# A change to a kernel

A Trainium2 kernel in raw Bass. Each change is traced through the code before it is run; then its result is given, and at the end why.

## The inputs

From the reference program:

~~~python
kernel_name = 'mk_gnn_resnorm_d2_gnn_r8_830ef0'
~~~

The reference program's inputs, by name, type and shape:

~~~text
x: float32 [6250, 64]
src: int32 [200000]
dst: int32 [200000]
edge_type_5: int32 [200000]
edge_weight: float32 [200000]
edge_weight_n2: float32 [200000]
L0_gnn_W0: float32 [5, 64, 64]
L0_gnn_Al0: float32 [5, 64, 64]
L0_gnn_Ar0: float32 [5, 64, 64]
L0_gnn_W1: float32 [5, 64, 64]
L0_gnn_Al1: float32 [5, 64, 64]
L0_gnn_Ar1: float32 [5, 64, 64]
L0_gnn_Wres: float32 [64, 64]
L0_gnn_bres: float32 [64]
L1_gnn_W: float32 [64, 64]
L1_gnn_b: float32 [64]
L1_gnn_deg_coeff: float32 [2]
L1_gnn_coeff_param: float32 [3]
L1_gnn_scale_param: float32 [1]
~~~

## The kernel

This version passes the check below. Parts that the changes do not touch are left out, as marked.

~~~python
from contextlib import ExitStack, contextmanager
import concourse.bass as bass
from concourse import mybir
F32 = mybir.dt.float32
I32 = mybir.dt.int32
ALU = mybir.AluOpType
ACT = mybir.ActivationFunctionType
AX = mybir.AxisListType
DVE, POOL, SP = mybir.EngineType.DVE, mybir.EngineType.Pool, mybir.EngineType.SP
P = 128
F = 64
T = 5
# ... lines 13 to 18 left out
NT = -(-NODES // P)
NPAD = NT * P
# ... lines 21 to 31 left out
STRIP = P
TWIN = 8
GROUPS = ROWS // 2
NGPAD = NPAD + P
# ... lines 36 to 39 left out
SB = 448
NSB = NPAD // SB
PAIRS = GROUPS // 2
# ... lines 43 to 45 left out
CH = 7
# ... lines 47 to 51 left out
def take(eng, sem, n=1):
    eng.wait_ge(sem, n).then_inc(sem, -n)
def build(nc, A, out):
    ctx = ExitStack()
    with ctx:
        scopes = []
        def sem(name, keep=False):
            if keep or not scopes:
                return ctx.enter_context(nc.semaphore(name))
            s = nc.alloc_semaphore(name)
            scopes[-1].append(s)
            return s
# ... lines 64 to 77 left out
        def sb(name, shape, dt=F32, c=ctx):
            return c.enter_context(nc.sbuf_tensor(name, shape, dt))
# ... lines 80 to 86 left out
        x_sb = sb("x_sb", [P, NT, F])
        sums_t = sb("sums_t", [P, NPAD + WIN])
        feat = sums_t[0:F, :]
        skip = sb("skip", [P, NT, F])
# ... lines 91 to 97 left out
        coeff = sb("coeff", [P, 8])
# ... lines 99 to 111 left out
        def chunks(eng, ahead, work):
            ahead(0, 0)
            with eng.Fori(0, NCH // 2) as i:
# ... lines 115 to 120 left out
        with scope() as s1, nc.Block() as block:
# ... lines 122 to 124 left out
            z, lg = (buf.ap().rearrange("p i f -> p (i f)")[:, 0:ROWLEN] for buf in (acc, skip))
            first = sb("first", [P, 2], I32, s1)
# ... lines 127 to 131 left out
            al, ar, wt = ([buf.ap().rearrange("p i f -> p (i f)")[0:F, ROWLEN + k * T * F:ROWLEN + (k + 1) * T * F].rearrange("k (t n) -> k t n", t=T) for k in ks]
                          for buf, ks in ((acc, (0, 1)), (acc, (2, 3)), (skip, (0, 1))))
# ... lines 134 to 150 left out
            def _(sp):
                sp.wait_ge(s_pad, 6)
                sp.dma_start(x_sb[:, 0:NT - 1, :], A["x"][0:(NT - 1) * P, :].rearrange("(i p) f -> p i f", p=P)).then_inc(s_x, 16)
                sp.dma_start(x_sb[0:LAST, NT - 1, :], A["x"][(NT - 1) * P:NODES, :]).then_inc(s_x, 16)
# ... lines 155 to 159 left out
                sp.dma_start(first[0:ROWS - 2, 1:2], A["dst"][0:full].rearrange("(g n) -> g n", n=2 * ROWLEN)[:, 0:1]
                             .rearrange("g (a o) -> g a o", a=1).to_broadcast([GROUPS - 1, 2, 1])).then_inc(s_first, 16)
                sp.dma_start(first[ROWS - 2:ROWS, 1:2], A["dst"][full:full + 1].partition_broadcast(2)).then_inc(s_first, 16)
                sp.wait_ge(s_off, 1)
                sp.dma_start(offs_d.ap(), off_i[0:ROWS, :]).then_inc(s_offd, 16)
                sp.dma_start(firsts_d.ap(), first[0:ROWS, :]).then_inc(s_offd, 16)
# ... lines 166 to 191 left out
            def _(act):
# ... lines 193 to 204 left out
                for l in range(2):
                    act.wait_ge(s_wt, l + 1)
                    act.activation(wt[l][:, :, :], ps_w[l][0:F, 0:T * F].rearrange("k (t n) -> k t n", t=T), ACT.Copy).then_inc(s_wtc, 1)
# ... lines 208 to 212 left out
                def copy(i, q):
                    act.activation(xs[q][:, :].rearrange("p (c f) -> p c f", f=F), x_sb[:, bass.ds(i * CH, CH), :], ACT.Copy).then_inc(s_xs, 1)
                def keep(i, q):
                    take(act, s_xturned)
                    for k, m in ((0, 4), (1, CH - 4)):
                        last = act.activation(feat[:, bass.ds(i * (CH * P) + k * 4 * P, m * P)], ps_turn[q][0:F, k * 512:k * 512 + m * P], ACT.Copy)
# ... lines 219 to 227 left out
                for q in range(2):
                    act.sem_inc(s_turn_free[q], 1)
                with act.Fori(0, JT // 2) as i:
                    for q in range(2):
                        take(act, s_turn_free[q])
                        act.activation(turn[0:ROWS, q, :, :], row[0:ROWS, :, bass.ds(i * (2 * P) + q * P, P)], ACT.Copy).then_inc(s_turn_in[q], 1)
            @block.vector
            def _(dve):
# ... lines 236 to 241 left out
                dve.memset(x_sb[:, NT - 1, :], 0.0).then_inc(s_pad, 1)
# ... lines 243 to 250 left out
                for l in range(2):
                    link(dve.tensor_tensor(al[l][:, :, :], al[l][:, :, :], ar[l][:, :, :], ALU.add))
                link(dve.tensor_reduce(asum[0][:, :, :], al[0].rearrange("k t (h d) -> k t h d", h=HEADS), AX.X, ALU.add))
                dve.tensor_reduce(asum[1][:, :], al[1][:, :, :], AX.X, ALU.add).then_inc(s_asum, 1)
# ... lines 255 to 257 left out
                dve.scalar_tensor_tensor(csm[:, 4:5], cin[:, 3:4], -1.0, cin[:, 3:4], ALU.mult, ALU.max).then_inc(s_csm, 1)
                dve.wait_ge(a, 3)
                link(dve.reciprocal(csm[:, 7:8], csm[:, 3:4]))
                link(dve.tensor_scalar(coeff[:, 0:3], csm[:, 0:3], csm[:, 7:8], None, ALU.mult))
                link(dve.scalar_tensor_tensor(coeff[:, 3:4], cin[:, 3:4], 0.0, csm[:, 6:7], ALU.max, ALU.add))
                link(dve.tensor_tensor(coeff[:, 4:5], coeff[:, 0:1], coeff[:, 1:2], ALU.subtract))
                link(dve.tensor_tensor(coeff[:, 5:6], coeff[:, 0:1], coeff[:, 1:2], ALU.min))
                link(dve.tensor_scalar(coeff[:, 6:7], coeff[:, 4:5], 0.0, 2.0, ALU.is_ge, ALU.mult))
                link(dve.tensor_scalar(coeff[:, 6:7], coeff[:, 6:7], -1.0, None, ALU.add))
                link(dve.tensor_tensor(coeff[:, 5:6], coeff[:, 5:6], coeff[:, 6:7], ALU.mult))
                link(dve.tensor_tensor(coeff[:, 7:8], coeff[:, 2:3], coeff[:, 3:4], ALU.mult))
# ... lines 269 to 272 left out
                link(dve.tensor_scalar(z[R, :], base, deg[R, 0:1], deg[R, 1:2], ALU.mult, ALU.add))
                dve.scalar_tensor_tensor(lg[R, :], z[R, :], -1.0, z[R, :], ALU.mult, ALU.max).then_inc(s_z, 1)
                link(dve.tensor_copy(first[R, 0:1], raw_d[R, 0:1]))
                link(dve.tensor_copy(first_f[R, :], first[R, :]))
                link(dve.tensor_scalar(off_f[R, 0, :], raw_d[R, :].rearrange("p (j q) -> p j q", q=P)[:, :, 0], first_f[R, 1:2], float(STRIP - TWIN), ALU.subtract, ALU.min))
                link(dve.tensor_scalar(off_f[R, 1, :], off_f[R, 0, :], first_f[R, 1:2], None, ALU.add))
                link(dve.memset(off_i[:, :], 0))
                dve.tensor_copy(off_i[R, :].rearrange("p (b k) -> p b k", b=2)[:, :, 0:HT], off_f[R, 0, :].rearrange("p (b k) -> p b k", b=2)).then_inc(s_off, 1)
                dve.scalar_tensor_tensor(row[R, A_IDX, :], raw_s[R, :], float(T), raw_t[R, :], ALU.mult, ALU.add)
# ... lines 282 to 293 left out
                dve.tensor_reduce(bad[R, 5:6], bad[R, 0:5], AX.X, ALU.add).then_inc(s_bad, 1)
                dve.scalar_tensor_tensor(lo, hi[R, :], float(-P), raw_s[R, :], ALU.mult, ALU.add)
                link(dve.scalar_tensor_tensor(key, hi[R, :], float(TWIN), key, ALU.mult, ALU.add))
                link(dve.tensor_tensor(base, raw_s[R, :], raw_d[R, :], ALU.not_equal))
                link(dve.tensor_tensor(base, base, row[R, A_W, :], ALU.mult))
                dve.wait_ge(s_sp, 1)
                link(dve.scalar_tensor_tensor(z[R, :], z[R, :], 0.0, lg[R, :], ALU.max, ALU.add))
                dve.tensor_tensor(base, base, z[R, :], ALU.mult).then_inc(s_rowready, 1)
# ... lines 302 to 307 left out
                for q in range(2):
                    dve.sem_inc(s_turned_free[q], 1)
                with dve.Fori(0, JT // 2) as i:
                    for q in range(2):
                        take(dve, s_turned[q])
                        dve.sem_inc(s_turn_free[q], 1)
                        for h in range(2):
                            last = dve.tensor_copy(edge.ap().rearrange("p a (r j) -> p a r j", j=JT)[:, 3 * h:3 * h + 3, 0:ROWS, bass.ds(2 * i + q, 1)].rearrange("p a r j -> p a (r j)"),
# ... lines 316 to 318 left out
            def _(pe):
# ... lines 320 to 342 left out
                with pe.Fori(0, JT // 2) as i:
# ... lines 344 to 350 left out
        def table_phase(layer):
# ... lines 352 to 354 left out
            with scope() as s2, nc.Block() as block:
# ... lines 356 to 365 left out
                def _(pool):
                    for q in range(2):
                        pool.memset(xt[q][F:P, :], 0.0).then_inc(s_zeros, 1)
                    if layer == 1:
                        pool.wait_ge(s_zeros, 2)
                        pool.tensor_tensor(x_sb[:, :, :], x_sb[:, :, :], bres[:, :].rearrange("p (o f) -> p o f", o=1).to_broadcast([P, NT, F]), ALU.add).then_inc(s_zeros, 1)
                        pool.wait_ge(s_zeros, 3)
                @block.vector
                def _(dve):
                    def inputs(i, q):
                        x = feat[:, bass.ds(i * (CH * P), CH * P)]
                        if layer == 0:
                            dve.tensor_copy(xt[q][0:F, :], x).then_inc(s_in, 1)
                        else:
                            dve.tensor_scalar(low[q][:, :], x, 0.0, None, ALU.min).then_inc(s_low, 1)
                            dve.tensor_scalar(high[q][:, :], x, 0.0, -1.0, ALU.max, ALU.add).then_inc(v, 1)
                            take(dve, v)
                            take(dve, s_exp)
                            dve.tensor_tensor(xt[q][0:F, :], low[q][:, :], high[q][:, :], ALU.add).then_inc(s_in, 1)
                    def messages(i, q):
                        take(dve, s_prod)
                        att = prod[q][:, :, T * F:T * F + natt]
                        dve.scalar_tensor_tensor(lk[q][:, :, :], att, SLOPE, att, ALU.mult, ALU.max).then_inc(s_lk, 1)
                        take(dve, s_att)
                        if layer == 1:
                            dve.tensor_scalar(lk[q][:, :, :], lk[q][:, :, :], 1.0, None, ALU.add).then_inc(v, 1)
# ... lines 392 to 395 left out
                        for c in range(CH):
# ... lines 397 to 405 left out
                            last = dve.tensor_tensor(o, h, g, ALU.mult)
# ... lines 407 to 409 left out
                def _(sp):
                    rows = tab_l[layer].ap().rearrange("(i p t) f -> p i (t f)", p=P, t=T)
                    def store(i, q):
                        take(sp, s_msg)
                        sp.sem_inc(s_prod_free, 1)
                        sp.dma_start(rows[:, bass.ds(i * CH, CH), :], msg[q][:, :, :]).then_inc(s_out[q], 16)
                    for q in range(2):
                        sp.sem_inc(s_out[q], 16)
# ... lines 418 to 430 left out
                def _(act):
# ... lines 432 to 435 left out
                    def products(i, q):
                        take(act, s_prod_free)
                        for c in range(CH):
                            take(act, s_h)
                            if layer:
                                act.activation(skip[:, bass.ds(i * CH + c, 1), :].rearrange("p c f -> p (c f)"), ps_h[c][:, T * F + natt:ncol], ACT.Copy)
                            act.activation(prod[q][:, c, :], ps_h[c][:, 0:T * F + natt], ACT.Copy).then_inc(s_prod if c == CH - 1 else s_h_free, 1)
                        take(act, s_lk)
                        act.sem_inc(s_h_free, 1)
# ... lines 445 to 448 left out
                    act.sem_inc(s_h_free, CH)
                    act.sem_inc(s_prod_free, 2)
                    chunks(act, inputs, products)
        def general_edges(n):
            with scope() as s5, nc.Block() as block:
# ... lines 454 to 461 left out
                def _(dve):
# ... lines 463 to 468 left out
                    with dve.Fori(0, JT) as i:
                        take(dve, s_out)
                        for k, arr in enumerate((A_SRC, A_DST)):
                            last = dve.tensor_copy(edge.ap().rearrange("p a (r j) -> p a r j", j=JT)[:, arr, 0:ROWS, bass.ds(i, 1)].rearrange("p r j -> p (r j)"),
# ... lines 473 to 475 left out
                def _(act):
                    act.wait_ge(s_f, 1)
                    act.sem_inc(s_back, 1)
                    with act.Fori(0, JT) as i:
                        take(act, s_back)
                        act.activation(turn[0:ROWS, :, :], rowf[0:ROWS, :, bass.ds(i * P, P)], ACT.Copy).then_inc(s_in, 1)
                @block.tensor
                def _(pe):
                    with pe.Fori(0, JT) as i:
# ... lines 485 to 501 left out
        def edge_phase(n, tabs, width, key, tables):
            ng = len(tabs)
            with scope() as s3, nc.Block() as block:
# ... lines 505 to 520 left out
                s_key, s_wm, s_sum = sem(f"s_key{n}"), sem(f"s_wm{n}"), sem(f"s_sum{n}")
# ... lines 522 to 527 left out
                def _(pool):
                    def gather(q, first=False):
                        take(pool, s_idx[q])
                        if not first:
# ... lines 532 to 536 left out
                    def scatter(q, done=None):
                        take(pool, s_out)
                        for k in range(BT):
                            if done is not None:
                                pool.wait_ge(s_add[k], done).then_inc(s_out_free[1 - q], 1)
                            pool.indirect_dma_start(tables[k].ap(), bass.IndirectOffsetOnAxis(ap=sidx[:, q, k:k + 1], axis=0),
                                                    outm[:, q, k, :], None, compute_op=ALU.add).then_inc(s_add[k], 16)
# ... lines 544 to 546 left out
                    with pool.Fori(0, NB // 2 - 1) as i:
# ... lines 548 to 558 left out
                def _(act):
                    for q in range(2):
                        act.sem_inc(s_idx_free[q], 1)
                    with act.Fori(0, NB // 2) as i:
                        for q in range(2):
                            take(act, s_idx_free[q])
                            for g in range(ng):
                                last = act.activation(idx[:, q, g, :], edge[:, tabs[g][1], bass.ds(i * (2 * BT) + q * BT, BT)], ACT.Copy)
                            last.then_inc(s_idx[q], 1)
                            act.activation(keyf[:, q, :], edge[:, key, bass.ds(i * (2 * BT) + q * BT, BT)], ACT.Copy).then_inc(s_keyf, 1)
                @block.tensor
                def _(pe):
                    pe.sem_inc(s_key_free, 1)
                    with pe.Fori(0, NB // 2) as i:
                        for q in range(2):
# ... lines 574 to 582 left out
                            last.then_inc(s_sum, 1)
                @block.vector
                def _(dve):
# ... lines 586 to 588 left out
                    for q in range(2):
                        dve.sem_inc(s_out_free[q], BT)
                    with dve.Fori(0, NB // 2) as i:
                        for q in range(2):
# ... lines 593 to 596 left out
                            dve.sem_inc(s_key_free, 1)
                            low = lower[:, :].rearrange("p (o c) -> p o c", o=1).to_broadcast([P, BT, P])
                            link(dve.tensor_tensor(before[:, :, :], same[:, :, :], low, ALU.mult))
# ... lines 600 to 602 left out
                            link(dve.tensor_tensor(dup[:, 2, :], dup[:, 1, :], dup[:, 0, :], ALU.mult))
                            take(dve, s_out_free[q], BT)
                            link(dve.tensor_tensor(sidx[:, q, :], dup[:, 2, :], keyf[:, q, :], ALU.add))
                            dve.wait_ge(s_got[q], i * (16 * BT * ng) + 16 * BT * ng).then_inc(s_idx_free[q], 1)
                            if n < 2:
                                wq = edge[:, A_W, bass.ds(at, BT)].rearrange("p (k o) -> p k o", o=1).to_broadcast([P, BT, F])
                                dve.tensor_tensor(wmsg[:, :, :], rows[:, q, 0, :, :], wq, ALU.mult).then_inc(s_wm, 1)
                            else:
                                link(dve.tensor_tensor(wmsg[:, :, :], rows[:, q, 0, :, 0:F], rows[:, q, 1, :, 0:F], ALU.mult))
                                link(dve.tensor_reduce(sc[:, 0, :], wmsg[:, :, :], AX.X, ALU.add))
                                link(dve.tensor_tensor(sc[:, 1, :], rows[:, q, 0, :, F], rows[:, q, 1, :, F], ALU.mult))
                                link(dve.tensor_scalar(sc[:, 1, :], sc[:, 1, :], EPS_SIM, None, ALU.max))
                                link(dve.reciprocal(sc[:, 2, :], sc[:, 1, :]))
                                link(dve.tensor_tensor(sc[:, 0, :], sc[:, 0, :], sc[:, 2, :], ALU.mult))
                                link(dve.tensor_scalar(sc[:, 3, :], sc[:, 0, :], 0.0, coeff[:, 0:1], ALU.max, ALU.mult))
                                link(dve.tensor_scalar(sc[:, 4, :], sc[:, 0, :], 0.0, coeff[:, 1:2], ALU.min, ALU.mult))
                                link(dve.tensor_tensor(sc[:, 3, :], sc[:, 3, :], sc[:, 4, :], ALU.add))
                                link(dve.tensor_tensor(sc[:, 5, :], sc[:, 3, :], edge[:, A_BASE, bass.ds(at, BT)], ALU.mult))
                                cq = sc[:, 5, :].rearrange("p (k o) -> p k o", o=1).to_broadcast([P, BT, F])
                                dve.tensor_tensor(wmsg[:, :, :], rows[:, q, 1, :, 0:F], cq, ALU.mult).then_inc(s_wm, 1)
                            take(dve, s_sum)
                            dve.sem_inc(s_rows_free[q], 1)
                            dve.tensor_copy(outm[:, q, :, :], ps_sum[:, :].rearrange("p (k f) -> p k f", k=BT)).then_inc(s_out, 1)
        def general_sums(n):
            with scope() as s6, nc.Block() as block:
# ... lines 628 to 636 left out
                def _(dve):
                    for k in range(BT):
                        dve.wait_ge(s_load[k % 2], 16 * (k // 2 + 1))
                        if k:
                            dve.wait_ge(s_used, k)
                            dve.tensor_tensor(acc[:, :, :], acc[:, :, :], buf[k % 2][:, :, :], ALU.add).then_inc(s_used, 1)
                        else:
                            dve.tensor_copy(acc[:, :, :], buf[0][:, :, :]).then_inc(s_used, 1)
                for other in (block.scalar, block.tensor, block.gpsimd):
                    other(lambda eng: eng.sem_inc(v, 1))
# ... lines 647 to 651 left out
        def fast_path(l):
            with scope() as s8, nc.Block() as block:
# ... lines 654 to 679 left out
                def _(pool):
                    for q in range(RB):
                        pool.sem_inc(s_rows_free[q], 1)
                    with pool.Fori(0, LOOPS) as i:
# ... lines 684 to 691 left out
                def _(act):
                    def zero(part, n):
                        return act.activation(part, zcol[:, 0:1].rearrange("p (a b) -> p a b", a=1).to_broadcast([P, n, STRIP]), ACT.Copy)
                    def pieces(k, u):
                        for piece in PER[u]:
# ... lines 697 to 700 left out
                            act.activation(turned[j][:, 0:(b - a) * P], ps_t[j][:, 0:(b - a) * P], ACT.Copy).then_inc(s_t_free, 1)
                            zero(strip[k][:, a:b, :], b - a).then_inc(s_piece, 1)
                    def indices(u, row):
                        act.activation(idx[:, u % RB, :], edge[:, A_IDX, bass.ds(row * JT, JT)], ACT.Copy).then_inc(s_idx[u % RB], 1)
                    for u in range(RB):
                        indices(u, u)
                    for j in range(2):
                        act.sem_inc(s_stored[j], 16)
# ... lines 709 to 711 left out
                    with act.Fori(0, LOOPS) as i:
# ... lines 713 to 721 left out
                def _(sp):
                    def store(slot, k):
                        for n, piece in enumerate(PIECES):
                            take(sp, s_piece)
                            if n == len(PIECES) - 1:
                                sp.sem_inc(s_zeroed[k], 1)
                            a, b = piece[0], piece[-1] + 1
                            j = side(k, piece)
                            sp.dma_start(adj.ap()[l, bass.ds(slot, 1), :, a * P:b * P].rearrange("o w n -> (o w) n"), turned[j][:, 0:(b - a) * P]).then_inc(s_stored[j], 16)
                    with sp.Fori(0, LOOPS) as i:
# ... lines 732 to 735 left out
                def _(pe):
# ... lines 737 to 748 left out
                    pe.sem_inc(s_t_free, 2)
                    with pe.Fori(0, LOOPS) as i:
# ... lines 751 to 764 left out
                def _(dve):
                    dve.memset(zcol[:, :], 0.0).then_inc(s_zc, 1)
                    dve.memset(feat[:, :], 0.0).then_inc(v_agg, 1)
                    dve.sem_inc(v, 1)
                    windows = {}
                    def per_edge(array, at, n, width):
                        return edge[:, array, bass.ds(at, n)].rearrange("p (k o) -> p k o", o=1).to_broadcast([P, n, width])
# ... lines 772 to 774 left out
                    def key(i, n):
                        at = i * (SLOTS * HT) + (n + l * (ET // 2))
                        dve.tensor_scalar(hot_key[:, n % KB, :], iota_f[:, :], edge[:, A_KEY, bass.ds(at, 1)], edge[:, A_BASE, bass.ds(at, 1)],
                                          ALU.is_equal, ALU.mult).then_inc(s_key, 1)
                    def add_sums(u):
                        take(dve, s_agg)
                        dve.sem_inc(s_rows_free[u % RB], 1)
                        take(dve, v_agg)
                        part = feat[:, bass.ds(windows[u], WIN)]
                        dve.tensor_tensor(part, part, ps_sum[u % 2][0:F, 0:WIN], ALU.add).then_inc(v_agg, 1)
# ... lines 785 to 787 left out
                    with dve.Fori(0, LOOPS) as i:
                        for u in range(SLOTS):
                            row = i * SLOTS + u
                            _, (windows[u],) = nc.values_load_multi_w_load_instructions(firsts[0:1, bass.ds(2 * row, 1)], engines=[DVE], min_val=0, max_val=NODES - 1, skip_runtime_bounds_check_because="the windows were checked")
                            e = i * (SLOTS * 8) + (u * 8 + l * ROWS * 8)
                            _, offv = nc.values_load_multi_w_load_instructions(offs[0:1, bass.ds(e, HT)], engines=[DVE], min_val=0, max_val=STRIP - TWIN, skip_runtime_bounds_check_because="the windows were checked")
# ... lines 794 to 797 left out
                            for k in range(HT):
# ... lines 799 to 801 left out
                                part = strip[st][:, :, bass.ds(offv[k], TWIN)]
                                dve.tensor_tensor(part, part, ps_b[n % KB][:, 0:NT * TWIN].rearrange("p (h w) -> p h w", w=TWIN), ALU.add).then_inc(v, 1)
# ... lines 804 to 808 left out
                            if u % 4 == 3:
                                take(dve, v)
                                dve.sem_inc(s_full[st], 1)
                                dve.sem_inc(v, 1)
                            dve.wait_ge(s_got[u % RB], i * (SLOTS // RB * JT * 16) + (u // RB + 1) * JT * 16).then_inc(s_idx_free[u % RB], 1)
                            dve.tensor_tensor(rows[:, u % RB, :, :], rows[:, u % RB, :, :], per_edge(A_W, row * JT, JT, F), ALU.mult).then_inc(s_wm, 1)
# ... lines 815 to 819 left out
        def turn_back(name, cols, k, eye):
            with scope() as s9, nc.Block() as block:
                stage = [sb(f"tb_{name}{q}", [P, CH * P], F32, s9) for q in range(2)]
# ... lines 823 to 825 left out
                def _(pool):
                    pool.sem_inc(s_sp, 1)
                    if k < P:
                        for q in range(2):
                            pool.memset(stage[q][k:P, :], 0.0).then_inc(s_sp, 1)
# ... lines 831 to 834 left out
                def _(act):
                    def keep(i, q):
                        take(act, s_out)
                        act.activation(acc[:, bass.ds(i * CH, CH), :], ps[q][:, 0:CH * F].rearrange("p (c f) -> p c f", f=F), ACT.Copy).then_inc(s_free, 1)
                    chunks(act, nothing, keep)
                @block.vector
                def _(dve):
                    def copy(i, q):
                        take(dve, s_free)
                        dve.tensor_copy(stage[q][0:k, :], cols[0:k, bass.ds(i * (CH * P), CH * P)]).then_inc(s_in, 1)
                    dve.sem_inc(s_free, 2)
                    chunks(dve, nothing, copy)
                @block.tensor
                def _(pe):
                    def turn(i, q):
                        take(pe, s_in)
                        for c in range(CH):
                            last = pe.matmul(ps[q][:, c * F:(c + 1) * F], stage[q][:, c * P:(c + 1) * P], eye, start=True, stop=True)
# ... lines 853 to 856 left out
        def turn_in():
            with scope() as s15, nc.Block() as block:
# ... lines 859 to 862 left out
                def _(pool):
                    pool.sem_inc(s_sp, 1)
# ... lines 865 to 868 left out
                def _(act):
                    with act.Fori(0, NT) as i:
                        take(act, s_out)
                        act.activation(feat[:, bass.ds(i * P, P)], ps[:, :], ACT.Copy).then_inc(s_free, 1)
                @block.vector
                def _(dve):
                    dve.sem_inc(s_free, 1)
                    with dve.Fori(0, NT) as i:
                        take(dve, s_free)
                        dve.tensor_copy(ti[:, :], acc[:, bass.ds(i, 1), :].rearrange("p o f -> p (o f)")).then_inc(s_in, 1)
                    take(dve, s_free)
                @block.tensor
                def _(pe):
                    with pe.Fori(0, NT) as i:
# ... lines 883 to 897 left out
        def layer_norm(dve, link, s_var, s_std, out_ap, src, tmp):
            link(dve.tensor_reduce(mom[:, 0, :], src[:, :, :], AX.X, ALU.add))
            link(dve.tensor_scalar(mom[:, 0, :], mom[:, 0, :], 1.0 / F, None, ALU.mult))
            link(dve.tensor_tensor(src[:, :, :], src[:, :, :], bc_n(mom[:, 0, :]), ALU.subtract))
            link(dve.tensor_tensor(tmp[:, :, :], src[:, :, :], src[:, :, :], ALU.mult))
            link(dve.tensor_reduce(mom[:, 1, :], tmp[:, :, :], AX.X, ALU.add))
            dve.tensor_scalar(mom[:, 1, :], mom[:, 1, :], 1.0 / F, EPS_LN, ALU.mult, ALU.add).then_inc(s_var, 1)
            dve.wait_ge(s_std, 1)
            link(dve.reciprocal(mom[:, 3, :], mom[:, 2, :]))
            return dve.tensor_tensor(out_ap, src[:, :, :], bc_n(mom[:, 3, :]), ALU.mult)
# ... lines 908 to 911 left out
        with ExitStack() as s4:
          unit_t = sb("unit_t", [P, NGPAD], F32, s4)
          wh_g = sb("wh_g", [P, GROUPS, F], F32, s4)
          s_whg = [sem(f"whg{k}", True) for k in range(2)]
          with scope() as s11, nc.Block() as block:
            v, s_var, s_std = sem("v_n1"), sem("s_var1"), sem("s_std1")
            s_stage, s_turned, s_xt, s_wh, s_skip, s_sq, s_nrm, s_tab, s_pad = (sem(f"n_{k}") for k in ("stage", "turned", "xt", "wh", "skip", "sq", "nrm", "tab", "pad"))
            s_rows = sem("n_rows")
            s_min, s_minT, s_u, s_ut, s_u_free = (sem(f"n_{k}") for k in ("min", "minT", "u", "ut", "u_free"))
            stage = [sb(f"nstage{q}", [P, CH * F], F32, s11) for q in range(2)]
# ... lines 922 to 930 left out
            def load_wh(eng, kind, k):
                with eng.Fori(0, GROUPS // 2) as g:
                    at = nc.values_load(firsts[0:1, bass.ds(8 * g + (4 * k + 1), 1)], engines=[kind], min_val=0, max_val=NODES - 1, skip_runtime_bounds_check_because="dst is below the number of nodes")
                    eng.dma_start(wh_g[:, bass.ds(2 * g + k, 1), :], wh_rows.ap()[bass.ds(at, STRIP), :].rearrange("p (o f) -> p o f", o=1)).then_inc(s_whg[k], 16)
            @block.gpsimd
            def _(pool):
# ... lines 937 to 940 left out
                pool.memset(unit_t[:, NPAD:NGPAD], 0.0).then_inc(s_pad, 1)
# ... lines 942 to 944 left out
            def _(sp):
                sp.wait_ge(s_skip, 1)
                sp.dma_start(wh_rows.ap()[0:NPAD, :].rearrange("(i p) f -> p i f", p=P), skip[:, :, :]).then_inc(s_tab, 16)
                sp.dma_start(wh_rows.ap()[NPAD:NGPAD, :].rearrange("(i p) f -> p i f", p=P), skip[:, 0:1, :]).then_inc(s_tab, 16)
                sp.wait_ge(s_tab, 32)
                sp.sem_inc(s_rows, 1)
                load_wh(sp, SP, 1)
            @block.scalar
            def _(act):
                def turned(i, q):
                    take(act, s_turned)
                    for k, m in ((0, 4), (1, CH - 4)):
                        last = act.activation(xt[q][0:F, k * 4 * P:(k * 4 + m) * P], ps_t[0:F, k, 0:m * P], ACT.Copy)
                    last.then_inc(s_xt, 1)
                def unit(i, q):
                    take(act, s_ut)
                    for k, m in ((0, 4), (1, CH - 4)):
                        last = act.activation(unit_t[:, bass.ds(i * (CH * P) + k * 4 * P, m * P)], ps_u[q][:, k, 0:m * P], ACT.Copy)
                    last.then_inc(s_u_free, 1)
                act.wait_ge(s_var, 1)
                act.activation(mom[:, 2, :], mom[:, 1, :], ACT.Sqrt).then_inc(s_std, 1)
                chunks(act, turned, nothing)
                act.wait_ge(s_sq, 1)
                act.activation(norm, mom[:, 0, :], ACT.Sqrt).then_inc(s_nrm, 1)
                chunks(act, nothing, unit)
            @block.tensor
            def _(pe):
                def turn(i, q):
                    take(pe, s_stage)
                    for c in range(CH):
                        last = pe.matmul(ps_t[0:F, c // 4, c % 4 * P:(c % 4 + 1) * P], stage[q][:, c * F:(c + 1) * F], ident[:, :], start=True, stop=True)
                    last.then_inc(s_turned, 1)
                    take(pe, s_xt)
                def products(i, q):
                    for c in range(CH):
                        last = pe.matmul(ps_h[q][:, c * F:(c + 1) * F], xt[q][:, c * P:(c + 1) * P], w2[:, :], start=True, stop=True)
                    last.then_inc(s_wh, 1)
                def unit(i, q):
                    take(pe, s_u)
                    for c in range(CH):
                        last = pe.matmul(ps_u[q][:, c // 4, c % 4 * P:(c % 4 + 1) * P], stage_u[q][:, c, :, :].rearrange("p a f -> p (a f)"), ident[:, :], start=True, stop=True)
                    last.then_inc(s_ut, 1)
                pe.wait_ge(s_pad, 2)
                chunks(pe, turn, products)
                pe.wait_ge(s_min, 1)
                pe.matmul(ps_h[0][0:1, 0:1], low[:, 1:2], ones[:, :], start=True, stop=True).then_inc(s_minT, 1)
                chunks(pe, nothing, unit)
            @block.vector
            def _(dve):
                def link(ins):
                    ins.then_inc(v, 1)
                    take(dve, v)
                def copy(i, q):
                    dve.tensor_copy(stage[q][:, :].rearrange("p (c f) -> p c f", f=F), x_sb[:, bass.ds(i * CH, CH), :]).then_inc(s_stage, 1)
                def bias(i, q):
                    take(dve, s_wh)
                    dve.tensor_tensor(skip[:, bass.ds(i * CH, CH), :], ps_h[q][:, 0:CH * F].rearrange("p (c f) -> p c f", f=F),
                                      b2[:, :].rearrange("p (o f) -> p o f", o=1).to_broadcast([P, CH, F]), ALU.add).then_inc(v, 1)
                def unit(i, q):
                    take(dve, s_u_free)
                    dve.tensor_tensor(stage_u[q][:, :, :, :], skip[:, bass.ds(i * CH, CH), :].rearrange("p c (o f) -> p c o f", o=1).to_broadcast([P, CH, 2, F]),
                                      mom[:, 2, bass.ds(i * CH, CH)].rearrange("p (c a b) -> p c a b", a=1, b=1).to_broadcast([P, CH, 2, F]), ALU.mult).then_inc(s_u, 1)
                link(dve.tensor_tensor(acc[:, :, :], acc[:, :, :], skip[:, :, :], ALU.add))
                link(dve.tensor_tensor(acc[:, :, :], acc[:, :, :], x_sb[:, :, :], ALU.add))
                link(layer_norm(dve, link, s_var, s_std, x_sb[:, :, :], acc, tmp))
                chunks(dve, copy, bias)
                take(dve, v, NCH)
                dve.sem_inc(s_skip, 1)
                link(dve.tensor_tensor(tmp[:, :, :], skip[:, :, :], skip[:, :, :], ALU.mult))
                dve.tensor_reduce(mom[:, 0, :], tmp[:, :, :], AX.X, ALU.add).then_inc(s_sq, 1)
                dve.wait_ge(s_nrm, 1)
                link(dve.tensor_scalar(mom[:, 1, :], norm, TINY, None, ALU.max))
                link(dve.reciprocal(mom[:, 2, :], mom[:, 1, :]))
                dve.sem_inc(s_u_free, 2)
                dve.wait_ge(s_pad, 4)
                dve.tensor_copy(nrm[:, 0:NT - 1], norm[:, 0:NT - 1])
                link(dve.tensor_copy(nrm[0:LAST, NT - 1:NT], norm[0:LAST, NT - 1:NT]))
                link(dve.tensor_reduce(low[:, 0:1], nrm[:, :], AX.X, ALU.min))
                dve.tensor_scalar(low[:, 1:2], low[:, 0:1], 2.0 * EPS_SIM ** 0.5, None, ALU.is_lt).then_inc(s_min, 1)
                dve.wait_ge(s_minT, 1)
                link(dve.scalar_tensor_tensor(flags[0:1, 1:2], ps_h[0][0:1, 0:1], 1.0, flags[0:1, 0:1], ALU.mult, ALU.add))
                chunks(dve, nothing, unit)
                take(dve, s_u_free, 2)
          def finish(eng, s):
            eng.tensor_scalar(skip[:, :, :], skip[:, :, :], coeff[:, 7:8], None, ALU.mult).then_inc(s, 1)
            eng.wait_ge(s, 1)
            eng.tensor_tensor(x_sb[:, :, :], x_sb[:, :, :], skip[:, :, :], ALU.add).then_inc(s, 1)
            eng.wait_ge(s, 2)
          def dense_path():
            with ExitStack() as s12:
                out_t = sums_t
                unit_g = sb("unit_g", [P, PAIRS, STRIP], F32, s12)
# ... lines 1037 to 1054 stand in the diff
                            sp.sem_inc(s_adj_free[k], 1)
                        half = GROUPS // 2
                        with sp.Fori(0, NSB) as b:
                            for p in range(PAIRS):
                                g = 2 * p
                                take(sp, s_adj_free[p % NBUF])
# ... lines 1061 to 1099 stand in the diff
                                            pe.wait_ge(s_whg[k], 16 * (GROUPS // 2))
                                    product(p - LAG)
# ... lines 1102 to 1110 stand in the diff
                    def _(act):
                        def keep(b):
                            take(act, s_o)
                            act.sem_inc(s_adj_free[(PAIRS - 1) % NBUF], 1)
                            act.activation(out_t[:, bass.ds(b * SB, SB)], ps_o[:, 0:SB], ACT.Copy).then_inc(s_o_free, 1)
                        def positive(b, first=False):
                            for p in range(PAIRS):
                                take(act, s_c)
                                act.activation(pos[:, p % 2, :, :], ps_c[p % 2][:, :, 0:SB], ACT.Relu, scale=coeff[:, 4:5]).then_inc(s_pos, 1)
# ... lines 1120 to 1128 stand in the diff
                        keep(NSB - 1)
                        take(act, s_o_free)
                    @block.vector
                    def _(dve):
# ... lines 1133 to 1149 stand in the diff
          with nc.Else():
            with scope() as s16, nc.Block() as block:
                wide = sb("wide", [P, NT, F + 1], F32, s16)
                s_wide, s_w, s_o = sem("s_wide"), sem("s_w"), sem("s_o16")
                @block.vector
                def _(dve):
                    dve.tensor_copy(wide[:, :, 0:F], skip[:, :, :]).then_inc(s_wide, 1)
                    dve.tensor_copy(wide[:, :, F], mom[:, 3, :]).then_inc(s_wide, 1)
                @block.sync
                def _(sp):
                    for k in range(2):
                        sp.wait_ge(s_whg[k], 16 * (GROUPS // 2))
                    sp.wait_ge(s_wide, 2)
                    sp.dma_start(tab_g.ap().rearrange("(i p) f -> p i f", p=P), wide[:, :, :]).then_inc(s_w, 16)
                    sp.wait_ge(s_w, 16)
                for other in (block.scalar, block.tensor, block.gpsimd):
                    other(lambda eng: eng.sem_inc(s_o, 1))
            general_path(2)
            with scope() as _, nc.Block() as block:
                s_sg, s_o = sem("s_sg"), sem("s_other")
                @block.vector
                def _(dve):
                    dve.tensor_scalar(acc[:, :, :], acc[:, :, :], coeff[:, 6:7], None, ALU.mult)
                    finish(dve, s_sg)
                for other in (block.scalar, block.tensor, block.gpsimd, block.sync):
                    other(lambda eng: eng.sem_inc(s_o, 1))
        with scope() as s14, nc.Block() as block:
            nbuf = [sb(f"fin{k}", [P, NT, F], F32, s14) for k in range(2)]
            v, s_var, s_std = sem("v_n2"), sem("s_var2"), sem("s_std2")
            s_fin, s_out = sem("s_fin"), sem("s_out")
            @block.sync
            def _(sp):
                sp.wait_ge(s_fin, 1)
                sp.dma_start(out[0:(NT - 1) * P, :].rearrange("(i p) f -> p i f", p=P), nbuf[1][:, 0:NT - 1, :]).then_inc(s_out, 16)
                sp.dma_start(out[(NT - 1) * P:NODES, :], nbuf[1][0:LAST, NT - 1, :]).then_inc(s_out, 16)
                sp.wait_ge(s_out, 32)
            @block.scalar
            def _(act):
                act.wait_ge(s_var, 1)
                act.activation(mom[:, 2, :], mom[:, 1, :], ACT.Sqrt).then_inc(s_std, 1)
            @block.vector
            def _(dve):
                def link(ins):
                    ins.then_inc(v, 1)
                    take(dve, v)
                link(dve.tensor_tensor(coeff[:, 6:7], coeff[:, 6:7], coeff[:, 3:4], ALU.mult))
                link(dve.scalar_tensor_tensor(acc[:, :, :], acc[:, :, :], coeff[:, 6:7], x_sb[:, :, :], ALU.mult, ALU.add))
                layer_norm(dve, link, s_var, s_std, nbuf[1][:, :, :], acc, nbuf[0]).then_inc(s_fin, 1)
_INS = ["x", "src", "dst", "edge_type_5", "edge_weight", "edge_weight_n2", "L0_gnn_W0", "L0_gnn_Al0", "L0_gnn_Ar0",
        "L0_gnn_W1", "L0_gnn_Al1", "L0_gnn_Ar1", "L0_gnn_Wres", "L0_gnn_bres", "L1_gnn_W", "L1_gnn_b",
        "L1_gnn_deg_coeff", "L1_gnn_coeff_param", "L1_gnn_scale_param"]
def kernel(**inputs):
    import numpy as _np
    import concourse.bacc as _bacc
    from concourse import mybir as _mybir
    from concourse.bass_utils import run_bass_kernel_spmd as _run
    nc = _bacc.Bacc("TRN2", target_bir_lowering=False, num_devices=1)
    arrays, args = {}, {}
    for name in _INS:
        a = _np.ascontiguousarray(inputs[name])
        arrays[f"in_{name}"] = a
        args[name] = nc.dram_tensor(f"in_{name}", a.shape, _mybir.dt.from_np(a.dtype), kind="ExternalInput").ap()
    out = nc.dram_tensor("out", (NODES, F), F32, kind="ExternalOutput").ap()
    build(nc, args, out)
    r = _run(nc, [arrays], core_ids=[0])
    return r.results[0]["out"]
~~~

## The check

Each version is built for the chip and then run in the instruction-level simulator with its race detector on. The run must end, and the outputs must be finite and agree with the reference within bounds. A version can fail by a data race, a semaphore race, a deadlock, NaN or inf, wrong values, a read of memory that it has not written, or a refusal by the build. The simulator fills memory that was never written with NaN and refuses most reads of bytes that still belong to an earlier tile.

## Change 1, to the kernel above

~~~diff
--- before.py
+++ after.py
@@ -1037,18 +1037,24 @@
                 unit_s = sb("unit_s", [P, 2, SB], F32, s12)
                 NBUF = 7
                 adj_b = edge.ap().rearrange("p a e -> p (a e)")[:, 0:NBUF * 2 * SB].rearrange("p (k g n) -> p k g n", k=NBUF, g=2)
-                LAG = 3
-                CB = LAG + 1
-                pos = sb("pos", [P, 2, 2, SB], F32, s12)
-                con = sb("con", [P, CB, 2, SB], F32, s12)
+                LAG = 4
+                CB = 7
                 with scope() as s13, nc.Block() as block:
+                    pos = sb("pos", [P, 2, 2, SB], F32, s13)
+                    con = sb("con", [P, CB, 2, SB], F32, s13)
                     ps_c = [psum(f"ps_c{k}", [P, 2, 512], s13) for k in range(2)]
                     ps_o = psum("ps_o", [P, 512], s13)
-                    s_ug, s_us, s_us_free, s_c, s_pos, s_blend, s_con, s_o, s_o_free = (
-                        sem(f"d_{n}") for n in ("ug", "us", "us_free", "c", "pos", "blend", "con", "o", "o_free"))
-                    s_us0, s_sum = sem("d_us0"), sem("d_sum")
+                    s_ug, s_us_free, s_c, s_pos, s_blend, s_o, s_o_free = (
+                        sem(f"d_{n}") for n in ("ug", "us_free", "c", "pos", "blend", "o", "o_free"))
+                    s_sum = sem("d_sum")
+                    s_us = [sem(f"d_us{q}") for q in range(2)]
+                    s_con = [sem(f"d_con{k}") for k in range(2)]
                     s_adj = [sem(f"d_adj{k}") for k in range(NBUF)]
                     s_adj_free = [sem(f"d_adj_free{k}") for k in range(NBUF)]
+                    def weigh(eng, p, b):
+                        eng.wait_ge(s_blend, b * PAIRS + (p + 1))
+                        eng.wait_ge(s_adj[p % NBUF], b * (16 * PAIRS // NBUF) + (p // NBUF + 1) * 16)
+                        eng.tensor_tensor(con[:, p % CB, :, :], con[:, p % CB, :, :], adj_b[:, p % NBUF, :, :], ALU.mult).then_inc(s_con[p % 2], 1)
                     @block.sync
                     def _(sp):
                         for k in range(NBUF):
@@ -1061,39 +1067,47 @@
                                 sp.dma_start(adj_b[:, p % NBUF, :, :], adj.ap()[g // half, g % half + 1:g % half + 3, :, bass.ds(b * SB, SB)].rearrange("g w n -> w g n")).then_inc(s_adj[p % NBUF], 16)
                     @block.gpsimd
                     def _(pool):
+                        def stage(b, q):
+                            take(pool, s_us_free)
+                            pool.tensor_copy(unit_s[:, q, :], unit_t[:, bass.ds(b * SB, SB)]).then_inc(s_us[q], 1)
+                        pool.sem_inc(s_us_free, 1)
                         with pool.Fori(0, PAIRS) as p:
                             for h in range(2):
                                 at = nc.values_load(firsts[0:1, bass.ds(8 * p + (4 * h + 1), 1)], engines=[POOL], min_val=0, max_val=NODES - 1, skip_runtime_bounds_check_because="dst is below the number of nodes")
                                 pool.tensor_copy(unit_g[h * F:(h + 1) * F, bass.ds(p, 1), :].rearrange("p o w -> p (o w)"), unit_t[h * F:(h + 1) * F, bass.ds(at, STRIP)]).then_inc(s_ug, 1)
                         pool.wait_ge(s_ug, GROUPS)
-                        finish(pool, s_sum)
-                        with pool.Fori(1, NSB) as b:
-                            take(pool, s_us_free)
-                            for h in range(2):
-                                pool.tensor_copy(unit_s[h * F:(h + 1) * F, h, :], unit_t[h * F:(h + 1) * F, bass.ds(b * SB, SB)]).then_inc(s_us, 1)
+                        stage(1, 1)
+                        with pool.Fori(0, NSB // 2 - 1) as i:
+                            for q in range(2):
+                                for p in range(0, PAIRS, 2):
+                                    weigh(pool, p, 2 * i + q)
+                                stage(2 * i + (q + 2), q)
+                        for b in range(NSB - 2, NSB):
+                            for p in range(0, PAIRS, 2):
+                                weigh(pool, p, b)
                     @block.tensor
                     def _(pe):
-                        def cosines(b, p, first):
+                        def cosines(b, q, p, first):
                             if p == 0:
-                                take(pe, s_us, 2)
+                                take(pe, s_us[q])
                             if first:
                                 pe.wait_ge(s_ug, 2 * (p + 1))
                             if not first or p >= 2:
                                 pe.wait_ge(s_blend, b * PAIRS + (p - 1))
                             for h in range(2):
-                                last = pe.matmul(ps_c[p % 2][:, h, 0:SB], unit_g[:, p, :], unit_s[:, h, :], start=True, stop=True)
+                                last = pe.matmul(ps_c[p % 2][:, h, 0:SB], unit_g[h * F:(h + 1) * F, p, :], unit_s[h * F:(h + 1) * F, q, :], start=True, stop=True)
                             last.then_inc(s_c, 1)
                         def product(p):
                             if p == 0:
                                 take(pe, s_o_free)
-                            take(pe, s_con)
+                            take(pe, s_con[p % 2])
                             for h in range(2):
                                 last = pe.matmul(ps_o[h * F:(h + 1) * F, 0:SB], wh_g[:, 2 * p + h, :], con[:, p % CB, h, :],
                                                  start=(p == 0), stop=(p == PAIRS - 1), skip_group_check=True)
                             last.then_inc(s_adj_free[p % NBUF] if p < PAIRS - 1 else s_o, 1)
-                        def block_of_sources(b, first=False):
+                        def block_of_sources(b, q, first=False):
                             for p in range(PAIRS):
-                                cosines(b, p, first)
+                                cosines(b, q, p, first)
                                 if p >= LAG:
                                     if first and p == LAG:
                                         for k in range(2):
@@ -1102,9 +1116,11 @@
                                 elif not first:
                                     product(PAIRS + p - LAG)
                         pe.sem_inc(s_o_free, 1)
-                        block_of_sources(0, True)
-                        with pe.Fori(1, NSB) as b:
-                            block_of_sources(b)
+                        block_of_sources(0, 0, True)
+                        block_of_sources(1, 1)
+                        with pe.Fori(1, NSB // 2) as i:
+                            for q in range(2):
+                                block_of_sources(2 * i + q, q)
                         for p in range(PAIRS - LAG, PAIRS):
                             product(p)
                     @block.scalar
@@ -1120,9 +1136,7 @@
                                 if p == LAG - 1 and not first:
                                     keep(b - 1)
                             act.sem_inc(s_us_free, 1)
-                        for h in range(2):
-                            act.wait_ge(s_us0, 1)
-                            act.activation(unit_s[h * F:(h + 1) * F, h, :], unit_t[h * F:(h + 1) * F, 0:SB], ACT.Copy).then_inc(s_us, 1)
+                        act.activation(unit_s[:, 0, :], unit_t[:, 0:SB], ACT.Copy).then_inc(s_us[0], 1)
                         positive(0, True)
                         with act.Fori(1, NSB) as b:
                             positive(b)
@@ -1133,17 +1147,15 @@
                         def blend(p):
                             take(dve, s_pos)
                             dve.scalar_tensor_tensor(con[:, p % CB, :, :], ps_c[p % 2][:, :, 0:SB], coeff[:, 5:6], pos[:, p % 2, :, :], ALU.mult, ALU.add).then_inc(s_blend, 1)
-                        def weigh(p, b):
-                            dve.wait_ge(s_blend, b * PAIRS + (p + 1))
-                            dve.wait_ge(s_adj[p % NBUF], b * (16 * PAIRS // NBUF) + (p // NBUF + 1) * 16)
-                            dve.tensor_tensor(con[:, p % CB, :, :], con[:, p % CB, :, :], adj_b[:, p % NBUF, :, :], ALU.mult).then_inc(s_con, 1)
-                        dve.memset(unit_s[:, :, :], 0.0).then_inc(s_us0, 1)
+                        dve.scalar_tensor_tensor(x_sb[:, :, :], skip[:, :, :], coeff[:, 7:8], x_sb[:, :, :], ALU.mult, ALU.add).then_inc(s_sum, 1)
+                        dve.wait_ge(s_sum, 1)
                         with dve.Fori(0, NSB) as b:
                             blend(0)
                             for p in range(PAIRS):
                                 if p < PAIRS - 1:
                                     blend(p + 1)
-                                weigh(p, b)
+                                if p % 2 == 1:
+                                    weigh(dve, p, b)
                 turn_back("dense", out_t, P, eye2[:, :])
           with nc.If(flag(1) == 0):
             dense_path()
~~~

### Trace

1. The hunks, in order.
- Setup: LAG 3→4, CB 4→7. `pos` and `con` move from s12 to s13. `s_us` and `s_con` become pairs, `s_us0` goes, and `weigh` takes an engine.
- Pool: `finish` goes. `stage` fills one slot of `unit_s`, and Pool weighs the even pairs.
- PE: cosines contract 64 partitions each. Products take `s_con[p % 2]`. Blocks 0 and 1 are peeled.
- ACT: one copy fills `unit_s[:, 0, :]`.
- DVE: one `scalar_tensor_tensor` replaces `finish`, the memset goes, and only odd pairs are weighed.

2. Constants. Several definitions are left out. `b * (16 * PAIRS // NBUF)` needs PAIRS divisible by 7, and the old `p % 4` slots running on across blocks need divisibility by 4. ROWS is at most 128 partitions, so PAIRS = 28, GROUPS = 56, ROWS = 112. `x` has 6250 rows, so NT = -(-NODES // P) is 49. NPAD is then 6272 and NSB 14. `NSB // 2` is exact, and 28 % 7 = 0 keeps `con` slots continuous over blocks.

3. Can a blend overwrite a live `con` slot? Blend p+1 writes the slot of pair p-6. It takes `s_pos`, which follows `s_c` of cosines p+1, issued after product(p-4). The Trainium skill's TensorE page states that MATMULs complete in program order, so product p-6 is finished, and it had taken the `s_con` of its weigh. At a block edge, blend(0) replaces pair 21 and product(23) was issued at p=27. Blend(3) replaces pair 24, and product(24) stands between cosines 0 and 1. Closed, for Pool's weigh as well as DVE's.

4. Does product p take the right increment? Pool alone raises `s_con[0]`, for 0, 2, ..., 26. DVE alone raises `s_con[1]`, for odd pairs. Tail calls `product(PAIRS + p - LAG)` are 24, 25, 26, 27 with matching parity. Each semaphore has one ordered producer, so Pool and DVE finishing out of order does no harm.

5. Pool reads `con` and `adj_b`. For p=0, b=0 it waits `s_blend >= 1` and `s_adj[0] >= 16`. For p=8, b=0: `s_blend >= 9`, `s_adj[1] >= 32`. For p=26, b=1: `s_blend >= 55`, `s_adj[5] >= 64 + 64`. Slot 5 has had pairs 5, 12, 19, 26 in each block, eight loads, hence 128. Could two loads in flight fill a count together? SP takes `s_adj_free` of the slot first, and that comes after the product of the previous user, hence after its weigh. One load per slot is outstanding. Slot 6's last release is ACT's `keep` after `s_o`, which is also after product 27.

6. `unit_s`. ACT fills slot 0 and raises `s_us[0]`. Pool's own `sem_inc(s_us_free, 1)` lets `stage(1, 1)` fill slot 1. Could ACT's increment after block 0 meet that first take? Block 0 cannot get past cosines 4 without product(0), which needs Pool's weigh of pair 0, issued after `stage(1, 1)`. So no. `stage(2, 0)` needs the increment after `positive(0)`; by then ACT has taken all 28 `s_c`, so cosines of block 0 are done with slot 0. ACT's increment for block 1 needs block 1's even weighs, behind `stage(2, 0)`. Each take therefore meets one known increment.

7. Last trips. Pool's loop ends with i = NSB/2 - 2: blocks up to NSB-3, stages up to NSB-1. The source end is (NSB-1)*448 + 448 = NPAD, in bounds. The static blocks NSB-2 and NSB-1 weigh without staging. PE runs 0, 1, then 2..NSB-1, taking `s_us[q]` once per block. Increments are NSB/2 per slot and takes the same. `s_us_free` ends at 2; the old code left 1 by the same count, and nothing else takes it in this block.

8. Is there a cycle? DVE issues blend(p+1) before weighing p. Cosines p+1 come after product(p-4), whose weigh on DVE has been issued and on Pool needs only blend(p-4) and its load. Load p needs product(p-7), which PE issues after cosines(p-3). At a block edge, `keep(b - 1)` sits at ACT p=3, and PE has product(27) after cosines 3 and product(0) after cosines 4, which takes `s_o_free`. This matches. Pool's `stage(b+2)` waits for ACT's end of block b, while cosines of b+1 have the other slot ready. Block b's weighs up to 26 are issued before that wait, so block b can end. No cycle.

9. The shorter contraction. `unit_t` is built from `stage_u` with the vector broadcast over two copies of F, so both 64-row halves hold the same vectors. `unit_g[h*F:(h+1)*F, p, :]` holds window h. Window h times the h half of `unit_s[:, q, :]` is what the full contraction against zeros gave. Operands start together at 0 or 64, both legal row starts.

10. Does row tiling collide in PSUM? The skill's PSUM page warns that different row tiles may not write one bank together. h=0 and h=1 write `ps_c[..][:, h, ...]`, each h being 512 fp32, one 2 KiB bank. The next pair uses the other two banks, and a bank is always met by the same row tile within cosines. Products go to `ps_o`. `s_blend >= b*28 + p - 1` guards reuse, that being the blend of pair p-2; ACT's read precedes that blend through `s_pos`. Closed.

11. The removed `finish`. The old form also scaled `skip` in place. Later printed dense-path reads are of `x_sb`, `acc` and `sums_t`; `wide` and the other `finish` are in the Else. `wh_rows` was read out of `skip` before `s_tab` reached 32. The new operation computes skip * coeff7 + x_sb elementwise, output exactly over its second input, both inputs from partition 0. `dve.wait_ge(s_sum, 1)` closes it.

12. The removed memset and `s_us0`. Every byte of both slots is now written over all 128 partitions before PE takes `s_us[q]`. The `s_ug` waits remain for block 0 and reach 56 at p=27, ahead of block 1.

13. Operand legality. Pool's `tensor_tensor` and copies use SBUF only. Pool's neighbouring instructions write different slots. Fp32 `con` in place is elementwise.

14. Space. Old peak above s12's other tensors: pos 7168 + con 14336 + turn_back stages 2*3584 = 28672 bytes. New: pos 7168 + con 7*3584 = 25088, 32256 bytes, freed before the stages. Growth is 3584 bytes. JT and several buffers are left out, so the total cannot be formed; this remains a small risk. Semaphores grow by one.

15. Weighing. The riskiest new access is Pool's in-place weigh of `con` beside DVE's blends, closed by `eng.wait_ge(s_blend, ...)` before it and `take(pe, s_con[p % 2])` with PE order after it. No fault found; the residual doubt is SBUF space. The forecast is a pass.

Verdict before the run: it passes the check (chance of passing: 84 in 100).

### Result

The version passed the check. It also gave the right result on a Trainium2 chip.

## Why change 1 passed

A near version failed with a semaphore race:

~~~text
SemaphoreRace: Pool (I-9251) increments semaphore 177:d_us from 0 to 1 and is not ordered after PE (I-9534)'s wait for it >= 1, which can be met by Activation (I-10367) (incremented it to 1) and also by this update: on hardware the wait may pass after either.
~~~

From that version to this one:

~~~diff
--- before.py
+++ after.py
@@ -1045,7 +1045,8 @@
                     ps_c = [psum(f"ps_c{k}", [P, 2, 512], s13) for k in range(2)]
                     ps_o = psum("ps_o", [P, 512], s13)
-                    s_ug, s_us, s_us_free, s_c, s_pos, s_blend, s_o, s_o_free = (
-                        sem(f"d_{n}") for n in ("ug", "us", "us_free", "c", "pos", "blend", "o", "o_free"))
+                    s_ug, s_us_free, s_c, s_pos, s_blend, s_o, s_o_free = (
+                        sem(f"d_{n}") for n in ("ug", "us_free", "c", "pos", "blend", "o", "o_free"))
                     s_sum = sem("d_sum")
+                    s_us = [sem(f"d_us{q}") for q in range(2)]
                     s_con = [sem(f"d_con{k}") for k in range(2)]
                     s_adj = [sem(f"d_adj{k}") for k in range(NBUF)]
@@ -1069,5 +1070,5 @@
                         def stage(b, q):
                             take(pool, s_us_free)
-                            pool.tensor_copy(unit_s[:, q, :], unit_t[:, bass.ds(b * SB, SB)]).then_inc(s_us, 1)
+                            pool.tensor_copy(unit_s[:, q, :], unit_t[:, bass.ds(b * SB, SB)]).then_inc(s_us[q], 1)
                         pool.sem_inc(s_us_free, 1)
                         with pool.Fori(0, PAIRS) as p:
@@ -1089,5 +1090,5 @@
                         def cosines(b, q, p, first):
                             if p == 0:
-                                take(pe, s_us)
+                                take(pe, s_us[q])
                             if first:
                                 pe.wait_ge(s_ug, 2 * (p + 1))
@@ -1136,5 +1137,5 @@
                                     keep(b - 1)
                             act.sem_inc(s_us_free, 1)
-                        act.activation(unit_s[:, 0, :], unit_t[:, 0:SB], ACT.Copy).then_inc(s_us, 1)
+                        act.activation(unit_s[:, 0, :], unit_t[:, 0:SB], ACT.Copy).then_inc(s_us[0], 1)
                         positive(0, True)
                         with act.Fori(1, NSB) as b:
~~~

The most fragile place is the handover of `unit_s`, because slot 0 is first filled by ACT and slot 1 by Pool, with nothing ordering the two. `take(pe, s_us[q])` keeps it right: before block 0 only ACT's copy raises `s_us[0]`, and before block 1 only Pool's `stage(1, 1)` raises `s_us[1]`. `stage(2, 0)` also raises `s_us[0]`. It first takes `s_us_free`, whose second increment ACT gives after all 28 `s_c` of block 0, and therefore after PE's first take.

The near version had one `s_us` for both slots. Its message says that PE's wait for `d_us` >= 1 could be met by Activation's increment or by Pool's. The Pool increment is likely that of `stage(1, 1)`, since the message gives ids and no source lines. PE could then start block 0 on Pool's increment while ACT was still writing slot 0. Bad data from that is not run.

The deciding rule, that an increment which a wait did not count but which could also meet it must be ordered after that wait or after the increments it counted, is what the message reports broken. That engines are ordered only through semaphores comes from the skill's architecture page. The same split protects `con`: `s_con[p % 2]` has only Pool for even pairs and only DVE for odd ones.

The trace in hindsight. The forecast was right. Step 6 decided it: it followed both `s_us` semaphores and `s_us_free` and found one known increment behind each take. Step 4 did the same for `s_con`. Recounted: `s_us_free` ends at 2, the last wait tested in step 5 is 128, the growth is 3584 bytes and semaphores rise by one. Step 2 inferred PAIRS = 28 from left-out definitions, and step 14 could form no space total. The build settles that the space suffices. The chip run gave the right result.

To carry over. When a double-buffered tile gets different engines as producers of its slots, check that each slot has its own semaphore or that the increments of a shared one are ordered, and that a later increment is ordered after the consumer's earlier take or after the increment which that take counted.
